# A change to a kernel

A Trainium2 kernel in raw Bass. Each change is traced through the code before it is run; then its result is given, and at the end why.

## The inputs

From the reference program:

~~~python
kernel_name = 'mk_conv_seq_d4_conv_nchw512_r2_ba6bea'
~~~

The reference program's inputs, by name, type and shape:

~~~text
x: float32 [8, 256, 32, 32]
L0_conv_gn_w: float32 [256]
L0_conv_gn_b: float32 [256]
L0_conv_qkv_w: float32 [768, 256]
L0_conv_qkv_b: float32 [768]
L0_conv_proj_w: float32 [256, 256]
L0_conv_proj_b: float32 [256]
L1_conv_pre_g: float32 [256]
L1_conv_pre_b: float32 [256]
L1_conv_norm_g: float32 [256]
L1_conv_norm_b: float32 [256]
L1_conv_post_g: float32 [256]
L1_conv_post_b: float32 [256]
L1_conv_pos_emb: float32 [1, 256, 32, 32]
L1_conv_wq: float32 [256, 256]
L1_conv_wk: float32 [256, 256]
L1_conv_wv: float32 [256, 256]
L1_conv_wq0: float32 [128, 256]
L1_conv_wq1: float32 [128, 256]
L1_conv_wk0: float32 [128, 256]
L1_conv_wk1: float32 [128, 256]
L1_conv_wv0: float32 [128, 256]
L1_conv_wv1: float32 [128, 256]
L1_conv_sa_w1: float32 [32, 256, 1, 1]
L1_conv_sa_b1: float32 [32]
L1_conv_sa_w2: float32 [32, 32, 3, 3]
L1_conv_sa_b2: float32 [32]
L1_conv_sa_w3: float32 [1, 32, 1, 1]
L1_conv_sa_b3: float32 [1]
L1_conv_ff_w1: float32 [256, 512]
L1_conv_ff_b1: float32 [256]
L1_conv_ff_w2: float32 [256, 256]
L1_conv_ff_b2: float32 [256]
L1_conv_out_w: float32 [256, 256]
L1_conv_out_b: float32 [256]
L2_conv_gn_w: float32 [256]
L2_conv_gn_b: float32 [256]
L2_conv_qkv_w: float32 [768, 256]
L2_conv_qkv_b: float32 [768]
L2_conv_proj_w: float32 [256, 256]
L2_conv_proj_b: float32 [256]
L3_conv_gn_w: float32 [256]
L3_conv_gn_b: float32 [256]
L3_conv_qkv_w: float32 [768, 256]
L3_conv_qkv_b: float32 [768]
L3_conv_out_w: float32 [256, 256]
L3_conv_out_b: float32 [256]
~~~

## The kernel

This version passes the check below. Parts that the changes do not touch are left out, as marked.

~~~python
from contextlib import ExitStack
import numpy as np
import concourse.bass as bass
from concourse import mybir
F32 = mybir.dt.float32
F32R = mybir.dt.float32r
ALU = mybir.AluOpType
ACT = mybir.ActivationFunctionType
AX = mybir.AxisListType
P = 128
SAMPLES = 8
C = 256
CT = C // P
SIDE = 32
T = SIDE * SIDE
HALF = 512
NH = T // HALF
KT = T // P
D = 32
GROUP = 4
QT = HALF // P
PACK = []
# ... lines 23 to 33 left out
AT = {}
# ... lines 35 to 38 left out
COLS = _c
class Attention:
    def __init__(self, name, wide, units, ctiles, scale, biased, lead, spread):
        self.name, self.wide, self.units, self.ctiles = name, wide, units, ctiles
        self.scale, self.biased = scale, biased
        self.lead, self.spread = lead, spread
        self.items = 4 if wide else KT
        self.tiles = 1 if wide else 2
        self.slots = self.items // 2 if wide else self.items
        self.maxima = 4 * NH if wide else GROUP * QT * NH
        self.steps = [(u, qh) for u in range(units) for qh in range(NH)] if wide else \
                     [(g, qh) for qh in range(NH) for g in range(units)]
        assert sum(lead) == sum(spread) == self.maxima
NARROW_LEAD, NARROW_SPREAD = [0, 0, 6, 6, 6, 14], [5, 5, 5, 5, 5, 5, 2, 0]
PAIRS = 3
P_RING = 3
HEAD_SCALE = 1.0 / float(np.sqrt(D))
ATT0 = Attention("0", False, 2, 1, HEAD_SCALE, True, NARROW_LEAD, NARROW_SPREAD)
ATT1 = Attention("1", False, 2, 1, HEAD_SCALE, False, NARROW_LEAD, NARROW_SPREAD)
ATTM = Attention("m", True, 2, 1, 1.0 / float(np.sqrt(P)), False, [0, 0, 2, 2, 2, 2], [0, 4, 4, 0])
ATT2 = Attention("2", False, 2, 1, HEAD_SCALE, True, NARROW_LEAD, NARROW_SPREAD)
ATT3 = Attention("3", True, 1, 2, 1.0 / float(np.sqrt(C)), True, [0, 0, 0, 0, 4, 4], [0, 4, 4, 0])
LAYERS = (ATT0, ATT1, ATTM, ATT2, ATT3)
NORMS = 6
N_STEPS = sum(len(a.steps) for a in LAYERS)
N_TILES = sum(6 + len(a.steps) * a.items * a.tiles for a in LAYERS) + 3 * NH + 4 + 3 * NH
N_MX = sum(len(a.steps) * (a.maxima + 1 + a.wide) for a in LAYERS) + 2 * NORMS
N_SLOTS = sum(len(a.steps) * a.slots for a in LAYERS)
assert N_TILES % 2 == 0 and N_MX % 2 == 0 and N_SLOTS % P_RING == 0
PER = {
    "tile_full": N_TILES, "tile_read0": N_TILES // 2, "tile_read1": N_TILES // 2,
    "mx_full": N_MX, "mx_read": N_MX,
    "p_used": N_SLOTS, "p_summed": sum(len(a.steps) * a.slots for a in LAYERS if a.wide),
    "pair_ready": PAIRS * sum(len(a.steps) for a in LAYERS if not a.wide),
    "pair_used": PAIRS * sum(len(a.steps) for a in LAYERS if not a.wide), "border": 1,
    "acc_ready": sum(len(a.steps) for a in LAYERS if a.wide),
    "av_read": N_STEPS, "av_normed": N_STEPS, "nm_ready": N_STEPS, "row_ready": 16 * N_STEPS,
    "hi_ready": 4 * len(LAYERS),
# ... lines 77 to 81 left out
class Count:
    def __init__(self, b):
        self.b, self.n = b, {}
    def next(self, name, k=1):
        self.n[name] = self.n.get(name, 0) + k
        return self.at(name, self.n[name])
    def at(self, name, n):
        return self.b * PER[name] + n
    def tile(self):
        self.n["tile"] = self.n.get("tile", -1) + 1
        return self.n["tile"]
    def tile_free(self, n):
        return self.at("tile_read0", n // 2)
    def tile_read(self, n):
        return self.at("tile_read0", n // 2 + 1)
    def tile_full(self, n):
        return self.at("tile_full", n + 1)
    def mx(self, k=1):
        self.n["mx"] = self.n.get("mx", -1) + k
        return self.n["mx"]
def build_program(nc, x, pos, pack, out, vec_per_sample):
    PER["vec"] = vec_per_sample
    ctx = ExitStack()
    with ctx:
        def sb(name, shape, dt=F32):
            return ctx.enter_context(nc.sbuf_tensor(name, shape, dt))
        W = sb("weights", [P, COLS])
        ONES = sb("ones", [P, P])
        ONEROW = sb("one_row", [1, P], F32R)
        POWER = sb("power", [P, 2])
        BOUT = sb("folded_bias", [P, 3, CT])
        X = sb("x_res", [P, CT, T])
        A = sb("act_a", [P, CT, T])
        H = sb("act_h", [P, CT, T])
        E = sb("act_e", [P, CT, T])
        AO = sb("att_out", [P, CT, T])
        Q0 = sb("q_hi0", [P, T], F32R)
        K0 = sb("k_hi0", [P, T], F32R)
        VT = sb("v_tokens", [P, KT, C])
        QS = sb("q_stack", [P, NH, 2 * GROUP, HALF], F32R)
        KS = sb("k_stack", [P, 2 * GROUP, T], F32R)
        PR = sb("probs", [P, P_RING, 4, HALF])
        PAIR = sb("probs_pair", [P, 4, HALF])
        NOTE = sb("note", [P, 2])
        PAUSE = sb("pause", [P, 1])
        MC = sb("max_cols", [P, GROUP * QT, NH])
        NM = sb("neg_max", [P, GROUP * QT])
        NT_ = sb("neg_max_t", [GROUP * QT, P], F32R)
        AVS = sb("av_copy", [P, 2, HALF])
        RC = sb("recip", [P, HALF])
        ST = sb("stats", [P, CT, NH, 6])
        MV = sb("mean_var", [P, CT, 2])
        GM = sb("group_mean", [P, CT])
        DV = sb("deviation", [P, CT])
        SQ = sb("dev_squared", [P, CT])
        VV = sb("var_plus", [P, CT])
        VS = sb("group_var", [P, CT])
        VE = sb("var_eps", [P, CT])
        RS = sb("rstd", [P, CT])
        GA = sb("gn_scale", [P, CT])
        GB = sb("gn_shift", [P, CT])
        GT = sb("gn_shift_neg", [P, CT])
        WT = [ctx.enter_context(nc.psum_tensor(f"work{i}", [P, 2, HALF], F32)) for i in range(2)]
        AVP = ctx.enter_context(nc.psum_tensor("av", [P, HALF], F32))
        AV2 = ctx.enter_context(nc.psum_tensor("av2_or_sums", [P, HALF], F32))
        MX = [ctx.enter_context(nc.psum_tensor(f"mx{i}", [P, HALF], F32)) for i in range(2)]
        ACC = PAIR[:, 0, :]
        EDGE = SIDE + 2
        S1 = PAIR[0:3 * D, :, :].rearrange("p a b -> p (a b)")[:, 0:EDGE * EDGE].rearrange("p (r c) -> p r c", c=EDGE)
        PRF = PR[:, :, :, :].rearrange("p a b c -> p (a b c)")
        QSF = QS[:, :, :, :].rearrange("p a h n -> p (a h n)")
        S2 = PRF[0:D, 0:T]
        NR = KS[0:1, 0, :].rearrange("o (a n) -> o a n", a=2)
        NARROW_PARTS = {("q", "hi", 0): Q0[:, :], ("k", "hi", 0): K0[:, :]}
# ... lines 156 to 158 left out
        WIDE_PARTS = {(o, part, g): QSF[:, (4 * i + 2 * j + g) * T:(4 * i + 2 * j + g + 1) * T]
                      for i, part in enumerate(("hi", "lo")) for j, o in enumerate("qk") for g in range(2)}
        S = {n: ctx.enter_context(nc.semaphore(n)) for n in PER}
        consts = ctx.enter_context(nc.semaphore("consts"))
        folded_mm = ctx.enter_context(nc.semaphore("folded_mm"))
        folded = ctx.enter_context(nc.semaphore("folded"))
        CONSTS = 5
        def w(name, parts=P):
            a, n = AT[name]
            return W[0:parts, a:a + n]
        def wcol(name, i, parts=P, base=0):
            a, _ = AT[name]
            return W[base:base + parts, a + i:a + i + 1]
        def read(slot):
            return S[f"tile_read{slot}"]
        block = ctx.enter_context(nc.Block())
        @block.sync
        def _(sp):
# ... lines 177 to 179 left out
            with sp.Fori(0, SAMPLES) as b:
                c = Count(b)
                def stacks(att):
                    tiles = [c.tile() for _ in range(6)]
# ... lines 184 to 198 left out
                def rows(att):
                    for u, qh in att.steps:
                        n = c.mx(att.maxima + 1)
                        sp.wait_ge(S["mx_read"], c.at("mx_read", n + 1))
                        sp.dma_start(QS[96:97, qh, GROUP * u:GROUP * u + GROUP, :]
                                     .rearrange("o h (a n) -> o (h a) n", n=P).bitcast(F32),
                                     NT_[:, :].bitcast(F32)).then_inc(S["row_ready"], 16)
                        for _ in range(att.items * att.tiles):
                            c.tile()
                def wide_rows(att):
                    steps = len(att.steps)
                    for s in range(steps):
                        if s >= 2:
                            c.mx(1)
                        n = c.mx(att.maxima + 1)
                        sp.wait_ge(S["mx_read"], c.at("mx_read", n + 1))
                        sp.dma_start(NR[0:1, s % 2, :].rearrange("o (a n) -> o a n", n=P).bitcast(F32),
                                     NT_[0:QT, :].bitcast(F32)).then_inc(S["row_ready"], 16)
                        for _ in range(att.items * att.tiles):
                            c.tile()
                    c.mx(min(2, steps))
# ... lines 220 to 222 left out
                for _ in range(NH + 4):
                    c.tile()
# ... lines 225 to 229 left out
                for _ in range(3 * NH):
                    n = c.tile()
                sp.wait_ge(read(n % 2), c.tile_read(n))
                sp.dma_start(H[:, :, :], x[(b + 1) % SAMPLES].rearrange("(t p) n -> p t n", p=P))\
                  .then_inc(S["x_loaded"], 16)
# ... lines 235 to 238 left out
                for _ in range(NH):
                    c.tile()
# ... lines 241 to 243 left out
                for _ in range(NH):
                    n = c.tile()
                    sp.wait_ge(read(n % 2), c.tile_read(n))
                sp.dma_start(out[b].rearrange("(t p) n -> p t n", p=P), X[:, :, :]).then_inc(S["x_res_free"], 16)
            sp.wait_ge(S["x_res_free"], 16 * (SAMPLES + 1))
# ... lines 249 to 251 left out
        def _(pool):
# ... lines 253 to 258 left out
            with pool.Fori(0, SAMPLES) as b:
                c = Count(b)
                def rstd():
                    pool.wait_ge(S["gn_var"], c.next("gn_var"))
                    pool.tensor_tensor(RS[:, :], VE[:, :], POWER[:, :], ALU.pow).then_inc(S["gn_rstd"], 1)
                def pairs(att):
                    for _ in range(6):
                        c.tile()
                    for _ in att.steps:
                        for i in range(att.items):
                            made = [c.tile() for _ in range(att.tiles)]
                            m = slot[0]
                            slot[0] += 1
                            if i % 2 == 1 and i < 2 * PAIRS:
                                for n in made:
                                    pool.wait_ge(read(n % 2), c.tile_read(n))
                                if pair[0]:
                                    pool.wait_ge(S["pair_used"], c.at("pair_used", pair[0]))
                                pair[0] += 1
                                pool.tensor_tensor(PAIR[:, :, :].rearrange("p a b -> p (a b)"),
                                                   PR[:, (m - 1) % P_RING, :, :].rearrange("p a b -> p (a b)"),
                                                   PR[:, m % P_RING, :, :].rearrange("p a b -> p (a b)"), ALU.add)\
                                    .then_inc(S["pair_ready"], 1)
                def skip(att):
                    for _ in range(6 + len(att.steps) * att.items * att.tiles):
                        c.tile()
                    slot[0] += len(att.steps) * att.slots
                slot, pair = [0], [0]
                rstd()
                pairs(ATT0)
                pool.wait_ge(S["p_used"], c.at("p_used", slot[0]))
                pool.memset(S1, 0.0).then_inc(S["border"], 1)
                rstd()
                rstd()
                for _ in range(NH + 4):
                    c.tile()
                pairs(ATT1)
                skip(ATTM)
                for _ in range(3 * NH):
                    c.tile()
# ... lines 299 to 303 left out
        def _(act):
            act.wait_ge(S["x_res_free"], 16)
            act.wait_ge(consts, CONSTS)
            with act.Fori(0, SAMPLES) as b:
# ... lines 308 to 311 left out
                def qkv(att):
                    for i in range(6):
                        n = c.tile()
                        act.wait_ge(S["tile_full"], c.tile_full(n))
                        src = WT[n % 2][:, :, :].rearrange("p a b -> p (a b)")
                        if i < 4:
                            g, o = i // 2, "qk"[i % 2]
                            dst = (WIDE_PARTS if att.wide else NARROW_PARTS)[o, "hi", g]
                            if att.biased:
                                ins = act.activation(dst, src, ACT.Identity, bias=wcol(f"b{o}{att.name}", g))
                            else:
                                ins = act.activation(dst, src, ACT.Identity)
                            ins.then_inc(S["hi_ready"], 1)
                        else:
                            k = 4 * (i - 4)
                            act.activation(VT[:, k:k + 4, :].rearrange("p a b -> p (a b)"), src, ACT.Identity)\
                               .then_inc(read(n % 2), 1)
                def evacuate(att):
                    act.wait_ge(S["p_used"], c.at("p_used", slot_end[0]))
                    if steps[0]:
                        act.wait_ge(S["av_normed"], c.at("av_normed", steps[0]))
                    second = AV2 if (not att.wide or att.ctiles == 2) else None
                    if second is None:
                        act.activation(AVS[:, 0, :], AVP[:, :], ACT.Identity).then_inc(S["av_read"], 1)
                    else:
                        act.activation(AVS[:, 0, :], AVP[:, :], ACT.Identity)
                        act.activation(AVS[:, 1, :], second[:, :], ACT.Identity).then_inc(S["av_read"], 1)
                    steps[0] += 1
                slot_end = [0]
                def attention(att):
                    first_slot, first_sum = slot[0], summed[0]
                    for s in range(len(att.steps)):
                        for i in range(att.items):
                            for t in range(att.tiles):
                                half = i % 2 if att.wide else t
                                if half == 0 and slot[0] >= P_RING:
                                    act.wait_ge(S["p_used"], c.at("p_used", slot[0] - P_RING + 1))
                                    if att.wide and slot[0] - first_slot >= P_RING:
                                        act.wait_ge(S["p_summed"], c.at("p_summed", summed[0] - P_RING + 1))
                                if half == 0 and not att.wide:
                                    if s == 0 and i == 1:
                                        act.wait_ge(S["stack_ready1"], c.next("stack_ready1", 16 * 24))
                                    if i in (3, 5, 7):
                                        act.wait_ge(S["pair_ready"], c.next("pair_ready"))
                                n = c.tile()
                                act.wait_ge(S["tile_full"], c.tile_full(n))
                                act.activation(PR[:, slot[0] % P_RING, 2 * half:2 * half + 2, :], WT[n % 2][:, :, :],
                                               ACT.Exp, scale=att.scale).then_inc(read(n % 2), 1)
                                if half == 1:
                                    slot[0] += 1
                                    if att.wide:
                                        summed[0] += 1
                            if i == 0 and s > 0:
                                evacuate(att)
                        slot_end[0] = slot[0]
                    evacuate(att)
                for att in LAYERS:
                    qkv(att)
                    attention(att)
                    if att in (ATT0, ATT2, ATT3):
                        for _ in range(NH):
                            c.tile()
                    if att is ATT0:
                        act.wait_ge(S["border"], c.next("border"))
                        n = c.tile()
                        act.wait_ge(S["tile_full"], c.tile_full(n))
                        for j in range(3):
                            ins = act.activation(
                                S1[D * j:D * j + D, 1:SIDE + 1, 2 - j:2 - j + SIDE],
                                WT[n % 2][D * j:D * j + D, :, :].rearrange("p a (r c) -> p (a r) c", c=SIDE),
                                ACT.Silu, bias=wcol("bsa1", 0, D, D * j))
                        ins.then_inc(read(n % 2), 1)
                        n = c.tile()
                        act.wait_ge(S["tile_full"], c.tile_full(n))
                        act.activation(S2[:, :], WT[n % 2][0:D, :, :].rearrange("p a b -> p (a b)"), ACT.Silu,
                                       bias=wcol("bsa2", 0, D)).then_inc(read(n % 2), 1)
                        for nh in range(NH):
                            n = c.tile()
# ... lines 390 to 392 left out
                    if att is ATTM:
                        for dst, bias, func in ((H, "bff1", ACT.Silu), (E, "bff2", ACT.Identity),
                                                (A, "bffo", ACT.Identity)):
                            for nh in range(NH):
                                n = c.tile()
# ... lines 398 to 403 left out
        def _(dve):
# ... lines 405 to 411 left out
            with dve.Fori(0, SAMPLES) as b:
                c = Count(b)
                def chain(ins):
                    ins.then_inc(S["vec"], 1)
                    dve.wait_ge(S["vec"], c.next("vec"))
# ... lines 417 to 444 left out
                def apply_to(src, dst):
                    def apply(t, scale, shift):
                        dve.tensor_scalar(dst[:, t, :], src[:, t, :], scale, shift, ALU.mult, ALU.add)\
                           .then_inc(S["act_ready"], 1)
                        c.next("act_ready")
                    return apply
                def maxima(att, k):
                    for _ in range(k):
                        n = c.mx()
                        i = mi[0]
                        mi[0] += 1
                        dve.wait_ge(S["mx_full"], c.at("mx_full", n + 1))
                        if att.wide:
                            col, kh = i // NH, i % NH
                        else:
                            qt, kh, j = i // (NH * GROUP), i // GROUP % NH, i % GROUP
                            col = j * QT + qt
                        dve.tensor_reduce(MC[:, col, kh:kh + 1], MX[n % 2][:, :], AX.X, ALU.max)\
                           .then_inc(S["mx_read"], 1)
                    if mi[0] == att.maxima and k:
                        cols = QT if att.wide else GROUP * QT
                        dve.wait_ge(S["mx_read"], c.at("mx_read", n + 1))
                        dve.tensor_reduce(NM[:, 0:cols], MC[:, 0:cols, :], AX.X, ALU.max, negate=True)\
                           .then_inc(S["nm_ready"], 1)
                        c.next("nm_ready")
                mi = [0]
                def columns(att):
                    cols = QT if att.wide else GROUP * QT
                    n = c.mx()
                    if c.n.get("row_ready"):
                        dve.wait_ge(S["row_ready"], c.at("row_ready", c.n["row_ready"]))
                    dve.wait_ge(S["mx_full"], c.at("mx_full", n + 1))
                    dve.tensor_copy(NT_[0:cols, :], MX[n % 2][0:cols, 0:P]).then_inc(S["mx_read"], 1)
                    c.next("row_ready", 16)
                    mi[0] = 0
                def qkv(att):
                    parts = WIDE_PARTS if att.wide else NARROW_PARTS
                    for i in range(6):
                        n = c.tile()
                        if i < 4:
                            g, o = i // 2, "qk"[i % 2]
                            dve.wait_ge(S["hi_ready"], c.next("hi_ready"))
                            dve.scalar_tensor_tensor(
                                out=parts[o, "lo", g], in0=WT[n % 2][:, :, :].rearrange("p a b -> p (a b)"),
                                scalar=wcol(f"b{o}{att.name}", g) if att.biased else 0.0,
                                in1=parts[o, "hi", g].bitcast(F32), op0=ALU.add, op1=ALU.subtract)\
                                .then_inc(read(n % 2), 1)
                        maxima(att, att.lead[i])
                    columns(att)
                def normalize(att, s, dst):
                    u, qh = att.steps[s]
                    cols = slice(qh * HALF, (qh + 1) * HALF)
                    if att.wide:
                        n = c.mx()
                        dve.wait_ge(S["mx_full"], c.at("mx_full", n + 1))
                        dve.reciprocal(RC[:, :], MX[n % 2][:, :]).then_inc(S["mx_read"], 1)
                        dve.wait_ge(S["mx_read"], c.at("mx_read", n + 1))
                        dve.wait_ge(S["av_read"], c.next("av_read"))
                    else:
                        dve.wait_ge(S["av_read"], c.next("av_read"))
                        chain(dve.reciprocal(RC[:, :], AVS[:, 1, :]))
                    for d in range(att.ctiles):
                        ins = dve.tensor_tensor(dst[:, u + d, cols], AVS[:, d, :], RC[:, :], ALU.mult)
                    ins.then_inc(S["av_normed"], 1)
                def accumulate(att, i):
                    n = c.tile()
                    dve.wait_ge(read(n % 2), c.tile_read(n))
                    half, m = i % 2, wide_slot[0]
                    for jj in range(2):
# ... lines 514 to 522 left out
                        elif half == 1 and jj == 1:
                            ins.then_inc(S["p_summed"], 1)
                            dve.wait_ge(S["p_summed"], c.at("p_summed", c.n.get("p_summed", 0) + 1))
                        else:
                            chain(ins)
# ... lines 528 to 531 left out
                def slot_at(m):
                    return (m + slots_before[0]) % P_RING
                slots_before = [0]
                def attention(att, dst):
                    wide_slot[0] = 0
                    steps = len(att.steps)
                    slots_before[0] = sum(len(a.steps) * a.slots for a in LAYERS[:LAYERS.index(att)])
                    for s in range(steps):
                        for i in range(att.items):
                            if s + 1 < steps:
                                maxima(att, att.spread[i])
                                if i == att.items - 1:
                                    columns(att)
                            if s > 0 and i == (0 if att.wide else att.items - 1 if s + 1 < steps else 0):
                                normalize(att, s - 1, dst)
                            if att.wide:
                                accumulate(att, i)
                            else:
                                c.tile()
                                c.tile()
                    normalize(att, steps - 1, dst)
                def project(i, residual):
                    for nh in range(NH):
                        n = c.tile()
                        dve.wait_ge(S["tile_full"], c.tile_full(n))
                        for m in range(CT):
                            cols = slice(nh * HALF, (nh + 1) * HALF)
                            ins = dve.scalar_tensor_tensor(out=X[:, m, cols], in0=WT[n % 2][:, m, :],
                                                           scalar=BOUT[:, i, m:m + 1], in1=residual[:, m, cols],
                                                           op0=ALU.add, op1=ALU.add)
                        ins.then_inc(read(n % 2), 1)
                    dve.wait_ge(read(n % 2), c.tile_read(n))
# ... lines 564 to 569 left out
                def apply_pre(t, scale, shift):
                    chain(dve.tensor_scalar(A[:, t, :], X[:, t, :], scale, shift, ALU.mult, ALU.add))
                    dve.tensor_tensor(A[:, t, :], A[:, t, :], E[:, t, :], ALU.add).then_inc(S["act_ready"], 1)
                    c.next("act_ready")
                    dve.wait_ge(S["act_ready"], c.at("act_ready", c.n["act_ready"]))
# ... lines 575 to 577 left out
                for _ in range(2):
                    c.tile()
                for nh in range(NH):
                    n = c.tile()
# ... lines 582 to 590 left out
                for _ in range(2 * NH):
                    c.tile()
                for nh in range(NH):
                    n = c.tile()
                    dve.wait_ge(read(n % 2), c.tile_read(n))
                def apply_post(t, scale, shift):
                    chain(dve.scalar_tensor_tensor(out=X[:, t, :], in0=A[:, t, :], scalar=scale, in1=X[:, t, :],
                                                   op0=ALU.mult, op1=ALU.add))
                    chain(dve.tensor_scalar(X[:, t, :], X[:, t, :], shift, None, ALU.add))
# ... lines 600 to 613 left out
        def _(pe):
            def mm(dst, lhsT, rhs, start, stop, **kw):
                return nc.tensor.matmul(dst, lhsT, rhs, start=start, stop=stop, **kw)
# ... lines 617 to 627 left out
            with pe.Fori(0, SAMPLES) as b:
                c = Count(b)
                def new_tile():
                    n = c.tile()
                    if n >= 2:
                        pe.wait_ge(read(n % 2), c.tile_free(n))
                    return n, WT[n % 2]
                def new_bank():
                    n = c.mx()
                    if n >= 2:
                        pe.wait_ge(S["mx_read"], c.at("mx_read", n - 1))
                    return MX[n % 2]
                def group_means():
                    bank = new_bank()
                    pe.wait_ge(S["gn_mean"], c.next("gn_mean"))
                    mm(bank[:, 0:CT], w("gmean"), MV[:, :, 0], True, True).then_inc(S["mx_full"], 1)
                    bank = new_bank()
                    pe.wait_ge(S["gn_dev"], c.next("gn_dev"))
                    mm(bank[:, 0:CT], w("gmean"), VV[:, :], True, True).then_inc(S["mx_full"], 1)
                mi = [0]
                def maxima(att, s, k):
                    for _ in range(k):
                        u, qh = att.steps[s]
                        i = mi[0]
                        mi[0] += 1
                        bank = new_bank()
                        if att.wide:
                            qt, kh = i // NH, i % NH
                            q0 = qh * HALF + qt * P
                            for ct in range(att.ctiles):
                                ins = mm(bank[:, :], WIDE_PARTS["q", "hi", u + ct][:, q0:q0 + P],
                                         WIDE_PARTS["k", "hi", u + ct][:, kh * HALF:(kh + 1) * HALF],
                                         ct == 0, ct == att.ctiles - 1)
                        else:
                            qt, kh, j = i // (NH * GROUP), i // GROUP % NH, i % GROUP
                            q0 = qh * HALF + qt * P
                            if s == 0:
                                r = slice(D * j, D * j + D)
                                ins = mm(bank[:, :], Q0[r, q0:q0 + P], K0[r, kh * HALF:(kh + 1) * HALF], True, True,
                                         tile_position=(D * j, 0))
                            else:
                                h = GROUP * u + j
                                ins = mm(bank[:, :], QS[0:96, qh, h, qt * P:(qt + 1) * P],
                                         KS[0:96, h, kh * HALF:(kh + 1) * HALF], True, True)
                        ins.then_inc(S["mx_full"], 1)
                def columns(att):
                    cols = QT if att.wide else GROUP * QT
                    bank = new_bank()
                    pe.wait_ge(S["nm_ready"], c.next("nm_ready"))
                    nc.tensor.transpose(bank[0:cols, 0:P], NM[:, 0:cols], w("ident")).then_inc(S["mx_full"], 1)
                    mi[0] = 0
                def qkv(att, src_q, src_kv, wq, wk, wv):
                    tiles = []
                    for i in range(6):
                        n, tile = new_tile()
                        tiles.append(n)
                        if i < 4:
                            g, src, wt = i // 2, (src_q, src_kv)[i % 2], w((wq, wk)[i % 2])
                            wt = wt.rearrange("p (g k n) -> p g k n", g=2, k=CT)
                            for nh in range(NH):
                                for k in range(CT):
                                    ins = mm(tile[:, nh, :], wt[:, g, k, :], src[:, k, nh * HALF:(nh + 1) * HALF],
                                             k == 0, k == CT - 1)
                        else:
                            wt = w(wv).rearrange("p (k n) -> p k n", k=CT)
                            for t in range(4):
                                tok = (4 * (i - 4) + t) * P
                                for k in range(CT):
                                    ins = mm(tile[:, t // 2, t % 2 * C:(t % 2 + 1) * C], src_kv[:, k, tok:tok + P],
                                             wt[:, k, :], k == 0, k == CT - 1)
                        ins.then_inc(S["tile_full"], 1)
                        if att.lead[i]:
                            if mi[0] == 0:
                                for t in tiles[2:4] if att.ctiles == 2 else tiles[:2]:
                                    pe.wait_ge(read(t % 2), c.tile_read(t))
                            maxima(att, 0, att.lead[i])
                    columns(att)
                    for t in tiles[4:]:
                        pe.wait_ge(read(t % 2), c.tile_read(t))
                    if not att.wide:
                        pe.wait_ge(S["stack_ready0"], c.next("stack_ready0", 16 * 24))
                def scores(att, s, i, between):
                    u, qh = att.steps[s]
                    qs = slice(qh * HALF, (qh + 1) * HALF)
# ... lines 712 to 736 left out
                def values(att, s, i, made, between):
                    u, _ = att.steps[s]
                    for n in made:
                        pe.wait_ge(read(n % 2), c.tile_read(n))
                    if i == 0:
                        if step[0]:
                            pe.wait_ge(S["av_read"], c.at("av_read", step[0]))
                        step[0] += 1
                    pt = PR[:, slot[0] % P_RING, :, :]
                    if att.wide:
                        for jj in range(2):
# ... lines 748 to 752 left out
                            if jj == 1 and i % 2 == 1:
                                ins.then_inc(S["p_used"], 1)
                                slot[0] += 1
                            between()
                        if i == att.items - 1:
                            bank = new_bank()
                            pe.wait_ge(S["acc_ready"], c.next("acc_ready"))
                            mm(bank[:, :], ONES[:, :], ACC, True, True).then_inc(S["mx_full"], 1)
                        return
                    def sums(p, start, stop):
                        for j in range(GROUP):
                            ins = mm(AV2[D * j:D * j + D, :], ONES[:, 0:D], p[:, j, :], start, stop,
                                     tile_position=(0, D * j))
                        return ins
                    for j in range(GROUP):
                        h = GROUP * u + j
                        ins = mm(AVP[D * j:D * j + D, :], VT[:, i, D * h:D * h + D], pt[:, j, :], i == 0,
                                 i == KT - 1, tile_position=(0, D * j))
                    if i < 2 * PAIRS:
                        ins.then_inc(S["p_used"], 1)
                    between()
                    if i % 2 == 1 and i >= 3:
                        pe.wait_ge(S["pair_ready"], c.next("pair_ready"))
                        sums(PAIR, i == 3, False).then_inc(S["pair_used"], 1)
                    between()
                    if i >= 2 * PAIRS:
                        sums(pt, False, i == KT - 1).then_inc(S["p_used"], 1)
                    slot[0] += 1
                def attention(att):
                    behind = None
                    for s in range(len(att.steps)):
                        for i in range(att.items):
                            more = s + 1 < len(att.steps)
                            if i == 0:
                                pe.wait_ge(S["row_ready"], c.next("row_ready", 16))
                                if s == 1 and not att.wide:
                                    pe.wait_ge(S["stack_ready1"], c.next("stack_ready1", 16 * 24))
                            if more and i == att.items - 1:
                                columns(att)
                            left = [att.spread[i] if more else 0]
                            def between():
                                if left[0]:
                                    left[0] -= 1
                                    maxima(att, s + 1, 1)
                            made = scores(att, s, i, between)
                            if behind is not None:
                                if att.wide and i == 0:
                                    maxima(att, s + 1, left[0])
                                    left[0] = 0
                                values(att, *behind, between)
                            if left[0]:
                                maxima(att, s + 1, left[0])
                            behind = (s, i, made)
                    values(att, *behind, lambda: None)
                def dense(srcs, weights, ready):
                    wt = w(weights).rearrange("p (k n) -> p k n", n=C)
                    made = []
                    for nh in range(NH):
                        n, tile = new_tile()
                        if nh == 0:
                            ready()
                        made.append(n)
                        for m in range(CT):
                            for k in range(CT * len(srcs)):
                                ins = mm(tile[:, m, :], wt[:, k, m * P:(m + 1) * P],
                                         srcs[k // CT][:, k % CT, nh * HALF:(nh + 1) * HALF],
                                         k == 0, k == CT * len(srcs) - 1)
                        ins.then_inc(S["tile_full"], 1)
                    return made
                def normed():
                    pe.wait_ge(S["av_normed"], c.at("av_normed", step[0]))
                def wait_tiles(made):
                    def ready():
                        for n in made:
                            pe.wait_ge(read(n % 2), c.tile_read(n))
                    return ready
                group_means()
                pe.wait_ge(S["act_ready"], c.next("act_ready", 2))
                qkv(ATT0, A, A, "wq0", "wk0", "wv0")
                attention(ATT0)
                dense([AO], "wp0", normed)
                group_means()
                n, tile = new_tile()
                pe.wait_ge(S["act_ready"], c.next("act_ready", 2))
                w1 = w("sa1").rearrange("p (k n) -> p k n", k=CT)
                for nh in range(NH):
# ... lines 839 to 842 left out
                group_means()
                pe.wait_ge(read(n % 2), c.tile_read(n))
                n, tile = new_tile()
                w2 = w("sa2", 3 * D).rearrange("p (k n) -> p k n", k=3)
# ... lines 847 to 851 left out
                ins.then_inc(S["tile_full"], 1)
                pe.wait_ge(read(n % 2), c.tile_read(n))
                for nh in range(NH):
                    n, tile = new_tile()
                    mm(tile[:, 0, :], w("sa3", D), S2[:, nh * HALF:(nh + 1) * HALF], True, True)\
                        .then_inc(S["tile_full"], 1)
                pe.wait_ge(S["act_ready"], c.next("act_ready", 2))
                qkv(ATT1, H, H, "wq1", "wk1", "wv1")
                attention(ATT1)
                pe.wait_ge(S["act_ready"], c.next("act_ready", 2))
                qkv(ATTM, E, H, "mq", "mk", "mv")
                attention(ATTM)
                made = dense([AO, A], "ff1", normed)
                made = dense([H], "ff2", wait_tiles(made))
                dense([E], "ffo", wait_tiles(made))
                group_means()
                group_means()
                pe.wait_ge(S["act_ready"], c.next("act_ready", 2))
                qkv(ATT2, A, A, "wq2", "wk2", "wv2")
                attention(ATT2)
                dense([AO], "wp2", normed)
                group_means()
                pe.wait_ge(S["act_ready"], c.next("act_ready", 2))
                qkv(ATT3, A, A, "wq3", "wk3", "wv3")
                attention(ATT3)
                dense([AO], "wp3", normed)
                total.update(c.n)
            assert total["tile"] + 1 == N_TILES and total["mx"] + 1 == N_MX, (total, N_TILES, N_MX)
def lay_out(a):
    f = np.float32
    def rows(m, order):
        return np.asarray(m)[order]
    def stationary(m):
        return np.asarray(m).reshape(2, P, CT, P).transpose(3, 0, 2, 1).reshape(P, -1)
    def moving(m):
        m = np.asarray(m)
        return m.reshape(m.shape[0], -1, P).transpose(2, 1, 0).reshape(P, -1)
    def cols(v):
        return np.asarray(v).reshape(CT, P).T
    def padded(m):
        m = np.asarray(m)
        return np.concatenate([m, np.zeros((P - m.shape[0], m.shape[1]), f)])
    heads = np.arange(3 * C).reshape(C // D, 3, D)
    split = [heads[:, i].reshape(-1) for i in range(3)]
    plain = [np.arange(C) + i * C for i in range(3)]
    v = {}
    for l, order, proj in (("0", split, "proj"), ("2", split, "proj"), ("3", plain, "out")):
        wt, bs = a[f"L{l}_conv_qkv_w"], a[f"L{l}_conv_qkv_b"]
        v[f"wq{l}"], v[f"wk{l}"] = (stationary(rows(wt, order[i])) for i in range(2))
        v[f"wv{l}"] = moving(rows(wt, order[2]))
        v[f"wp{l}"] = moving(a[f"L{l}_conv_{proj}_w"])
        for i, n in enumerate(("bq", "bk", "bv")):
            v[f"{n}{l}"] = cols(rows(bs, order[i]))
        v[f"bp{l}"] = cols(a[f"L{l}_conv_{proj}_b"])
        v[f"gw{l}"], v[f"gb{l}"] = cols(a[f"L{l}_conv_gn_w"]), cols(a[f"L{l}_conv_gn_b"])
    one = {k[8:]: np.asarray(x) for k, x in a.items() if k.startswith("L1_conv_")}
    v["wq1"], v["wk1"], v["wv1"] = stationary(one["wq"]), stationary(one["wk"]), moving(one["wv"])
    v["mq"] = stationary(np.concatenate([one["wq0"], one["wq1"]]))
    v["mk"] = stationary(np.concatenate([one["wk0"], one["wk1"]]))
    v["mv"] = moving(np.concatenate([one["wv0"], one["wv1"]]))
    v["ff1"], v["ff2"], v["ffo"] = moving(one["ff_w1"]), moving(one["ff_w2"]), moving(one["out_w"])
    v["sa1"] = moving(np.tile(one["sa_w1"].reshape(D, C), (3, 1)))
    v["sa2"] = padded(one["sa_w2"].transpose(3, 1, 2, 0).reshape(3 * D, 3 * D))
    v["sa3"] = padded(np.tile(one["sa_w3"].reshape(1, D), (P, 1)).T)
    v["ident"] = np.eye(P, dtype=f)
    v["gmean"] = np.kron(np.eye(P // 8, dtype=f), np.full((8, 8), 1 / 8, f))
    for n in ("pre", "norm", "post"):
        v[f"gw{n}"], v[f"gb{n}"] = cols(one[f"{n}_g"]), cols(one[f"{n}_b"])
    v["bsa1"] = padded(np.tile(one["sa_b1"], 3)[:, None])
    v["bsa2"] = padded(one["sa_b2"][:, None])
    v["bsa3"] = np.tile(one["sa_b3"], P)[:, None]
    v["bff1"], v["bff2"], v["bffo"] = cols(one["ff_b1"]), cols(one["ff_b2"]), cols(one["out_b"])
    for n, width in PACK:
        assert v[n].shape == (P, width), (n, v[n].shape)
    return np.ascontiguousarray(np.concatenate([v[n] for n, _ in PACK], axis=1))
def kernel(**inputs):
# ... lines 928 to 935 left out
    args = [nc.dram_tensor(n, v.shape, F32, kind="ExternalInput").ap() for n, v in arrays.items()]
    out = nc.dram_tensor("out_dram", (SAMPLES, C, T), F32, kind="ExternalOutput").ap()
# ... lines 938 to 940 left out
VEC = 90
~~~

## The check

Each version is built for the chip and then run in the instruction-level simulator with its race detector on. The run must end, and the outputs must be finite and agree with the reference within bounds. A version can fail by a data race, a semaphore race, a deadlock, NaN or inf, wrong values, a read of memory that it has not written, or a refusal by the build. The simulator fills memory that was never written with NaN and refuses most reads of bytes that still belong to an earlier tile.

## Change 1, to the kernel above

~~~diff
--- before.py
+++ after.py
@@ -49,7 +49,9 @@
         self.steps = [(u, qh) for u in range(units) for qh in range(NH)] if wide else \
                      [(g, qh) for qh in range(NH) for g in range(units)]
         assert sum(lead) == sum(spread) == self.maxima
-NARROW_LEAD, NARROW_SPREAD = [0, 0, 6, 6, 6, 14], [5, 5, 5, 5, 5, 5, 2, 0]
+    def pairs(self, s):
+        return PAIRS if s + 1 < len(self.steps) and not self.wide else 0
+NARROW_LEAD, NARROW_SPREAD = [0, 0, 0, 8, 8, 16], [5, 5, 5, 5, 4, 4, 4, 0]
 PAIRS = 3
 P_RING = 3
 HEAD_SCALE = 1.0 / float(np.sqrt(D))
@@ -69,8 +71,8 @@
     "tile_full": N_TILES, "tile_read0": N_TILES // 2, "tile_read1": N_TILES // 2,
     "mx_full": N_MX, "mx_read": N_MX,
     "p_used": N_SLOTS, "p_summed": sum(len(a.steps) * a.slots for a in LAYERS if a.wide),
-    "pair_ready": PAIRS * sum(len(a.steps) for a in LAYERS if not a.wide),
-    "pair_used": PAIRS * sum(len(a.steps) for a in LAYERS if not a.wide), "border": 1,
+    "pair_ready": sum(a.pairs(s) for a in LAYERS for s in range(len(a.steps))),
+    "pair_used": sum(a.pairs(s) for a in LAYERS for s in range(len(a.steps))), "border": 1,
     "acc_ready": sum(len(a.steps) for a in LAYERS if a.wide),
     "av_read": N_STEPS, "av_normed": N_STEPS, "nm_ready": N_STEPS, "row_ready": 16 * N_STEPS,
     "hi_ready": 4 * len(LAYERS),
@@ -264,12 +266,12 @@
                 def pairs(att):
                     for _ in range(6):
                         c.tile()
-                    for _ in att.steps:
+                    for s in range(len(att.steps)):
                         for i in range(att.items):
                             made = [c.tile() for _ in range(att.tiles)]
                             m = slot[0]
                             slot[0] += 1
-                            if i % 2 == 1 and i < 2 * PAIRS:
+                            if i % 2 == 1 and i < 2 * att.pairs(s):
                                 for n in made:
                                     pool.wait_ge(read(n % 2), c.tile_read(n))
                                 if pair[0]:
@@ -351,7 +353,7 @@
                                 if half == 0 and not att.wide:
                                     if s == 0 and i == 1:
                                         act.wait_ge(S["stack_ready1"], c.next("stack_ready1", 16 * 24))
-                                    if i in (3, 5, 7):
+                                    if i % 2 == 1 and 0 < i // 2 <= att.pairs(s):
                                         act.wait_ge(S["pair_ready"], c.next("pair_ready"))
                                 n = c.tile()
                                 act.wait_ge(S["tile_full"], c.tile_full(n))
@@ -481,6 +483,7 @@
                     parts = WIDE_PARTS if att.wide else NARROW_PARTS
                     for i in range(6):
                         n = c.tile()
+                        maxima(att, att.lead[i])
                         if i < 4:
                             g, o = i // 2, "qk"[i % 2]
                             dve.wait_ge(S["hi_ready"], c.next("hi_ready"))
@@ -489,7 +492,6 @@
                                 scalar=wcol(f"b{o}{att.name}", g) if att.biased else 0.0,
                                 in1=parts[o, "hi", g].bitcast(F32), op0=ALU.add, op1=ALU.subtract)\
                                 .then_inc(read(n % 2), 1)
-                        maxima(att, att.lead[i])
                     columns(att)
                 def normalize(att, s, dst):
                     u, qh = att.steps[s]
@@ -681,11 +683,20 @@
                     for i in range(6):
                         n, tile = new_tile()
                         tiles.append(n)
+                        if att.lead[i] and mi[0] == 0:
+                            for t in tiles[2:4] if att.ctiles == 2 else tiles[:2]:
+                                pe.wait_ge(read(t % 2), c.tile_read(t))
+                        left = [att.lead[i]]
+                        def between(k):
+                            k = min(k, left[0])
+                            left[0] -= k
+                            maxima(att, 0, k)
                         if i < 4:
                             g, src, wt = i // 2, (src_q, src_kv)[i % 2], w((wq, wk)[i % 2])
                             wt = wt.rearrange("p (g k n) -> p g k n", g=2, k=CT)
                             for nh in range(NH):
                                 for k in range(CT):
+                                    between(2)
                                     ins = mm(tile[:, nh, :], wt[:, g, k, :], src[:, k, nh * HALF:(nh + 1) * HALF],
                                              k == 0, k == CT - 1)
                         else:
@@ -693,14 +704,11 @@
                             for t in range(4):
                                 tok = (4 * (i - 4) + t) * P
                                 for k in range(CT):
+                                    between(1)
                                     ins = mm(tile[:, t // 2, t % 2 * C:(t % 2 + 1) * C], src_kv[:, k, tok:tok + P],
                                              wt[:, k, :], k == 0, k == CT - 1)
                         ins.then_inc(S["tile_full"], 1)
-                        if att.lead[i]:
-                            if mi[0] == 0:
-                                for t in tiles[2:4] if att.ctiles == 2 else tiles[:2]:
-                                    pe.wait_ge(read(t % 2), c.tile_read(t))
-                            maxima(att, 0, att.lead[i])
+                        between(left[0])
                     columns(att)
                     for t in tiles[4:]:
                         pe.wait_ge(read(t % 2), c.tile_read(t))
@@ -768,15 +776,16 @@
                         h = GROUP * u + j
                         ins = mm(AVP[D * j:D * j + D, :], VT[:, i, D * h:D * h + D], pt[:, j, :], i == 0,
                                  i == KT - 1, tile_position=(0, D * j))
-                    if i < 2 * PAIRS:
+                    paired = 2 * att.pairs(s)
+                    if i < paired:
                         ins.then_inc(S["p_used"], 1)
                     between()
-                    if i % 2 == 1 and i >= 3:
+                    if i % 2 == 1 and 0 < i // 2 <= paired // 2:
                         pe.wait_ge(S["pair_ready"], c.next("pair_ready"))
                         sums(PAIR, i == 3, False).then_inc(S["pair_used"], 1)
                     between()
-                    if i >= 2 * PAIRS:
-                        sums(pt, False, i == KT - 1).then_inc(S["p_used"], 1)
+                    if i >= paired:
+                        sums(pt, i == 0, i == KT - 1).then_inc(S["p_used"], 1)
                     slot[0] += 1
                 def attention(att):
                     behind = None
@@ -809,8 +818,7 @@
                     made = []
                     for nh in range(NH):
                         n, tile = new_tile()
-                        if nh == 0:
-                            ready()
+                        ready(nh)
                         made.append(n)
                         for m in range(CT):
                             for k in range(CT * len(srcs)):
@@ -819,18 +827,19 @@
                                          k == 0, k == CT * len(srcs) - 1)
                         ins.then_inc(S["tile_full"], 1)
                     return made
-                def normed():
-                    pe.wait_ge(S["av_normed"], c.at("av_normed", step[0]))
+                def normed(half_steps):
+                    def ready(nh):
+                        pe.wait_ge(S["av_normed"], c.at("av_normed", step[0] - (0 if nh else half_steps)))
+                    return ready
                 def wait_tiles(made):
-                    def ready():
-                        for n in made:
-                            pe.wait_ge(read(n % 2), c.tile_read(n))
+                    def ready(nh):
+                        pe.wait_ge(read(made[nh] % 2), c.tile_read(made[nh]))
                     return ready
                 group_means()
                 pe.wait_ge(S["act_ready"], c.next("act_ready", 2))
                 qkv(ATT0, A, A, "wq0", "wk0", "wv0")
                 attention(ATT0)
-                dense([AO], "wp0", normed)
+                dense([AO], "wp0", normed(2))
                 group_means()
                 n, tile = new_tile()
                 pe.wait_ge(S["act_ready"], c.next("act_ready", 2))
@@ -861,7 +870,7 @@
                 pe.wait_ge(S["act_ready"], c.next("act_ready", 2))
                 qkv(ATTM, E, H, "mq", "mk", "mv")
                 attention(ATTM)
-                made = dense([AO, A], "ff1", normed)
+                made = dense([AO, A], "ff1", normed(1))
                 made = dense([H], "ff2", wait_tiles(made))
                 dense([E], "ffo", wait_tiles(made))
                 group_means()
@@ -869,12 +878,12 @@
                 pe.wait_ge(S["act_ready"], c.next("act_ready", 2))
                 qkv(ATT2, A, A, "wq2", "wk2", "wv2")
                 attention(ATT2)
-                dense([AO], "wp2", normed)
+                dense([AO], "wp2", normed(2))
                 group_means()
                 pe.wait_ge(S["act_ready"], c.next("act_ready", 2))
                 qkv(ATT3, A, A, "wq3", "wk3", "wv3")
                 attention(ATT3)
-                dense([AO], "wp3", normed)
+                dense([AO], "wp3", normed(1))
                 total.update(c.n)
             assert total["tile"] + 1 == N_TILES and total["mx"] + 1 == N_MX, (total, N_TILES, N_MX)
 def lay_out(a):
~~~

### Trace

1. The hunks, in order.
- `Attention.pairs(s)`: 3 for a narrow step that is not the last, else 0. `NARROW_LEAD`/`NARROW_SPREAD` get new values.
- `PER["pair_ready"]` and `PER["pair_used"]`: per-sample strides.
- Pool `pairs`: which items add two PR slots into PAIR.
- ACT `attention`: which items wait on `pair_ready`.
- DVE `qkv`: `maxima` moves ahead of the low-part instruction and its tile-read increment.
- PE `qkv`: maxima matmuls (MX banks) are interleaved with projection matmuls (WT banks); the wait on tile reads moves earlier.
- PE `values`: `p_used`, PAIR sums and direct sums into AV2 depend on `paired`.
- `dense`, `normed`, `wait_tiles`: one wait per half, on `av_normed` or `tile_read`.

2. Tables. Narrow maxima are GROUP*QT*NH = 4*4*2 = 32. Lead 8+8+16 = 32; spread 5*4+4*3+0 = 32, over 8 items. The class assert holds. `PAIRS` is a global read only when `pairs` is called, and `PER` is built after it is set.

3. Pair counts. A narrow layer has 4 steps, (0,0),(1,0),(0,1),(1,1); `pairs(s)` gives 3,3,3,0, so 9 per layer and 27 per sample. Pool increments at i=1,3,5 of three steps: 9. ACT waits at odd i with 0 < i//2 <= 3, so i=3,5,7: 9. PE waits at the same i, 9, and increments `pair_used` 9 times. All agree with the new strides. In a wide layer `att.pairs(s)` is 0, and PE returns before reaching those lines.

4. Can ACT overwrite a PR slot that Pool still reads? With three slots, i=3 reuses the slot of i=0; ACT waits for pair (0,1) at i=3, which also covers i=4. At i=5 the slot of i=2 is covered by the second pair, and at i=7 the slot of i=4 by the third. The next step's i=0 reuses the slot of i=5, also in the third pair. In the last step Pool reads nothing, and `act.wait_ge(S["p_used"], c.at("p_used", slot[0] - P_RING + 1))` covers PE.

5. Is `p_used` still one per slot, after the last reader? With `paired` 6: items 0..5 increment on the AVP matmul and 6,7 on the sums. With `paired` 0: every item increments on `sums(pt, i == 0, i == KT - 1)`, issued after the AVP matmuls. The Trainium skill states that matmuls start and complete in program order, so the increment covers both. Eight per step, as before.

6. AV2 accumulation. Ordinary steps: start at i=3 (`sums(PAIR, i == 3, False)`), continue at 5 and 7, then direct sums of items 6 and 7, the last with stop. Pairs (0,1),(2,3),(4,5) plus 6 and 7 count every key tile once. Last step: eight direct sums, start at i=0. Each j writes its own 32-partition quadrant, so one start does not clear another's bits. Would the earlier start overwrite AV2 before ACT copied it? `values` at i=0 waits `av_read` for the previous step, and that increment sits on the copy of `second`, that is AV2. Ordered.

7. Does a longer hold on slots cause a cycle in the last step? ACT at i=3 needs `p_used` of i=0, which PE gives in its iteration i=1 after scores(1). Scores at i need reads of earlier WT tiles by ACT only. No loop results.

8. PAIR's other names. `pool.memset(S1, 0.0)` waits `p_used` 32 of ATT0. The last PAIR sums, in step 2, precede it on PE, so both PE reads and Pool writes are finished. ACC in ATTM is written after tile reads that follow ATT1's matmuls. The first pair of ATT2 waits on tile reads that follow ATTM's. The gaps behind the narrow layers have only grown, since their last step no longer uses PAIR.

9. PE against DVE in narrow `qkv`. i=0..2: no maxima on either side; DVE does hi_ready, low part, read. i=3: PE takes tile 3 after the read of tile 1, then waits on reads of tiles 0 and 1, then puts 2 maxima before each of 4 matmuls, 8 in all. DVE, after the low part of tile 2, runs those 8 reductions before waiting for `hi_ready` of tile 3. Had the old DVE order been kept, DVE would wait for tile 3 while PE waited for a bank; the moved line removes that. i=4: new_tile waits on tile 2, already read; 8 maxima, one before each matmul; DVE first finishes the low part of tile 3, whose `tile_full` was already issued. i=5: 8 interleaved plus `between(left[0])` with 8 more; DVE takes 16 reductions. Totals 8+8+16, and bank order is the same on both sides.

10. The wide leads. ATTM `[0,0,2,2,2,2]`: at i=2 PE waits on tiles 0,1, whose reads DVE does at i=0,1, then two maxima precede the first matmul, and DVE starts i=2 with two. ATT3 `[0,0,0,0,4,4]`: at i=4 PE waits on tiles 2,3; DVE does both low parts before its i=4 maxima. No cycle.

11. Do the maxima read ready data? Narrow step 0 reads Q0 and K0, written by ACT for tiles 0 and 1; the read increment of each comes from DVE after its `hi_ready` wait. ATT3 reads groups 0 and 1: tiles 2,3 on the two read semaphores also cover 0,1. Accumulation: the WT group stays open while maxima write MX banks, which are other banks, so the start flag cannot clear its bits.

12. Spread. At i=6 PE flushes what `between` left, so all 32 precede `columns` at i=7; DVE does maxima for i=0..6 and then columns. The inside of `scores` is partly left out; the flush after it does not depend on how often it calls `between`. Step-1 maxima still begin at i=0 with 5 of them; the lines that order the group-1 stacks are left out, but that entry point is unmoved.

13. `normed` halves. Narrow step order has qh outermost, so `step[0] - 2` normalized steps cover (0,0),(1,0): the whole first half of AO. ATTM order is (0,0),(0,1),(1,0),(1,1): three done cover half 0 of both units. ATT3: (0,0) with ctiles 2 writes both channel tiles of half 0. So `normed(2)`, `normed(1)`, `normed(1)` match. The nh=1 tile waits for the full count. DVE then writes only columns 512..1023 while PE reads 0..511. In `ff1` the other source holds an earlier layer's output or ATTM's; the count covers both.

14. `wait_tiles` per half: ff2 nh=0 reads H columns 0..511, for both k; each tile carries all m of one half and its one read increment. The ACT body is left out, but the one-read-per-tile total in `PER` fits. Could ACT overwrite something sooner? H, E and A are rewritten only after `tile_full` of tiles that follow their readers on PE, the last reader of A being ff1 nh=1, before any ffo matmul.

15. Weighing. No count, bank or buffer came out unordered. The riskiest new access is the first-half read of AO in `dense`, closed by `step[0] - (0 if nh else half_steps)` together with the step orders. What remains open is in unprinted lines (scores, stacks). The forecast is that this version passes.

Verdict before the run: it passes the check (chance of passing: 88 in 100).

### Result

The version passed the check.

## Why change 1 passed

A near version deadlocked:

~~~text
DeadlockException: Deadlock detected!
simulate(): machine quiescent with 9 timeline(s) still parked — deadlock:
  Core 0: PE waits for DVE, DVE waits for ACT, ACT waits for PE.
  The program has branches, so an instruction said to be still to come may never run.
  Core 0: PE is stuck at I-5006 (Matmult, kernel.py:618): mx_read (Sem104) is 2 and must be >= 3. DVE I-2224 (TensorCopy, kernel.py:431) adds 1 on each pass of its loop, and DVE is stuck in that loop at I-2273; 467 more instructions would add to it.
[cut]
~~~

From that version to this one:

~~~diff
--- before.py
+++ after.py
@@ -484,4 +484,5 @@
                     for i in range(6):
                         n = c.tile()
+                        maxima(att, att.lead[i])
                         if i < 4:
                             g, o = i // 2, "qk"[i % 2]
@@ -492,5 +493,4 @@
                                 in1=parts[o, "hi", g].bitcast(F32), op0=ALU.add, op1=ALU.subtract)\
                                 .then_inc(read(n % 2), 1)
-                        maxima(att, att.lead[i])
                     columns(att)
                 def normalize(att, s, dst):
~~~

It could most easily have broken in `qkv`, where PE now issues maxima inside a projection tile before that tile's `tile_full`. What keeps it right is DVE's `maxima(att, att.lead[i])` standing ahead of `dve.wait_ge(S["hi_ready"], c.next("hi_ready"))`.

The near version had that call after the low-part instruction. In ATT0 `group_means` uses banks n=0 and 1, so `mx_read` is 2. At i=3 `between(2)` issues n=2 and n=3, whose waits ask for 1 and 2. After one matmul the next maximum, n=4, asks for 3. That is the message's "mx_read (Sem104) is 2 and must be >= 3".

DVE must free the bank but, by the code, was likely waiting for tile 3's `hi_ready`; ACT gives that only after `tile_full`; PE issues `tile_full` only after the blocked maximum. The message gives this circle: "PE waits for DVE, DVE waits for ACT, ACT waits for PE".

With the call first, DVE owes only the low part of tile 2 before its 8 reductions, and tile 2 is already complete on PE. The rule, from the code and confirmed by the message: the consumer must free banks before waiting for anything the producer signals after needing those banks.

On a chip. No chip run of this version is shown, and a pass in the simulator leaves that open.

The trace in hindsight. Step 9 decided it: it traced 8, 8 and 16 maxima and described the near version's circle.

Step 6 is false in its order: "continue at 5 and 7, then direct sums of items 6 and 7". The direct sum of item 6 comes before the PAIR sum at i=7; only item 7's follows it. Coverage, start at i=3 and the final stop are unaffected.

Steps 7 and 12 lean on the left-out body of `scores` and on the stack loads, step 13 on the left-out destination of each attention, step 14 on the left-out ACT body. The pass settles these for the simulator, including the group-1 stack read that step 12 left open.

To carry over. When matmuls into a two-bank ring are moved inside a tile's accumulation, before the tile's completion signal, check that the engine draining the ring does so before it waits on anything derived from that signal.
